# A change to a kernel

A Trainium2 kernel in Tile. Each change is traced through the code before it is run; then its result is given, and at the end why.

## The inputs

From the reference program:

~~~python
kernel_name = 'mk_hybrid_d1_jaxref_r4_4eb8dd'
~~~

The reference program's inputs, by name, type and shape:

~~~text
L0_attn_a_x: float32 [4, 1024, 256]
L0_attn_a_Wq: float32 [256, 256]
L0_attn_a_Wk: float32 [256, 256]
L0_attn_a_Wv: float32 [256, 256]
L0_attn_a_Wo: float32 [256, 256]
L0_attn_b_w_qkv: float32 [768, 256]
L0_attn_b_w_fc: float32 [256, 256]
L0_attn_b_b_fc: float32 [256]
L0_attn_b_gamma: float32 [256]
L0_attn_b_beta: float32 [256]
L0_ffn_norm_scale: float32 [256]
L0_ffn_gate_w: float32 [256, 8]
L0_ffn_gate_b: float32 [8]
L0_ffn_mlp1_w: float32 [8, 256, 1024]
L0_ffn_mlp1_b: float32 [8, 1024]
L0_ffn_mlp2_w: float32 [8, 512, 256]
L0_ffn_mlp2_b: float32 [8, 256]
~~~

## The kernel

This version passes the check below. Parts that the changes do not touch are left out, as marked.

~~~python
from contextlib import ExitStack
import concourse.bass as bass
import concourse.tile as tile
from concourse import mybir
from concourse.masks import make_identity
from concourse._compat import with_exitstack
F32 = mybir.dt.float32
F32R = mybir.dt.float32r
BF16 = mybir.dt.bfloat16
I32 = mybir.dt.int32
AF = mybir.ActivationFunctionType
ALU = mybir.AluOpType
AX = mybir.AxisListType
ET = mybir.EngineType
PSUM = bass.MemoryType.PSUM
DRAM = bass.MemoryType.DRAM
P = 128
EPS = 1e-5
MASKED = -(2.0**100)
D = 256
KC = 2
E = 8
I = 512
NI = I // P
RB = 2
BLK = RB * P
META = 5
ROW = D + META
BATCH_REGS = 4
class Lanes:
    def __init__(self):
        self.lanes = {}
    def add(self, lane, gen, parts, slots):
        self.lanes.setdefault(lane, []).append([gen, parts / slots, 0.0])
    def slot(self):
        for tasks in list(self.lanes.values()):
            if tasks:
                tasks[0][2] += tasks[0][1]
                while tasks and tasks[0][2] >= 1.0:
                    tasks[0][2] -= 1.0
                    if next(tasks[0][0], "end") == "end":
                        tasks.pop(0)
    def finish(self, lane):
        for gen, _, _ in self.lanes.pop(lane, []):
            for _ in gen:
                pass
    def busy(self):
        return any(self.lanes.values())
class Net:
    ROUTE_PARTS = 60
    def __init__(self, ctx, tc, T, args):
# ... lines 52 to 58 left out
        self.const = const = ctx.enter_context(tc.tile_pool(name="const", bufs=1))
        self.dram = ctx.enter_context(tc.tile_pool(name="dram", bufs=1, space=DRAM))
        ident = self.ident = const.tile([P, P], F32, tag="ident", name="ident")
        make_identity(nc, ident)
        self.neghalf = const.tile([P, 8], F32, tag="neghalf", name="neghalf")
        nc.gpsimd.memset(self.neghalf, -0.5)
    def moe_setup(self, early):
        nc, const, dram, T = self.nc, self.const, self.dram, self.T
        a = self.args
        self.ones_h = const.tile([P, P], BF16, tag="ones_h", name="ones_h")
        nc.gpsimd.memset(self.ones_h, 1.0)
        self.before_h = const.tile([P, P], BF16, tag="before_h", name="before_h")
# ... lines 71 to 75 left out
        self.rank = const.tile([P, E], F32, tag="rank", name="rank")
# ... lines 77 to 80 left out
        self.region = const.tile([P, E], F32, tag="region", name="region")
# ... lines 82 to 85 left out
        self.dest = const.tile([P, T // P], I32, tag="dest", name="dest")
        nc.gpsimd.iota(self.dest, pattern=[[P, T // P]], base=0, channel_multiplier=1)
        self.blk = const.tile([P, 1], F32, tag="blk", name="blk")
# ... lines 89 to 92 left out
        self.upto = const.tile([P, E, E], F32, tag="upto", name="upto")
# ... lines 94 to 98 left out
        self.ns = const.tile([P, KC], F32, tag="ns", name="ns_sb")
        nc.scalar.dma_start(out=self.ns, in_=a["norm_scale"])
        self.gw = const.tile([P, KC, E], F32, tag="gw", name="gw_sb")
# ... lines 102 to 105 left out
        self.gb = const.tile([P, E], F32, tag="gb", name="gb_sb")
        nc.scalar.dma_start(out=self.gb, in_=a["gate_b"].partition_broadcast(P))
        self.pads = dram.tile([BLK, ROW], F32, tag="pads", name="pads")
        pad = early.tile([P, RB, ROW], F32, tag="pad", name="pad")
        nc.gpsimd.memset(pad, 0.0)
        nc.gpsimd.iota(pad[:, :, D : D + 1].bitcast(I32), pattern=[[0, RB], [0, 1]], base=T, channel_multiplier=1)
        nc.scalar.dma_start(out=self.pads.rearrange("(p j) c -> p j c", j=RB), in_=pad)
        self.slots = {}
        self.acc = {"1": dram.tile([T, D], F32, tag="acc1", name="acc1"), "2": a["out"].rearrange("b s d -> (b s) d")}
        for r in "12":
            self.slots[r] = dram.tile([E * (self.CAP + BLK) + BLK, ROW], F32, tag=f"slots{r}", name=f"slots{r}")
            nc.scalar.dma_start(
                out=self.slots[r][E * (self.CAP + BLK) :, :].rearrange("(p j) c -> p j c", j=RB), in_=pad
            )
        self.w1s = dram.tile([E, P, 2, KC, 2 * I], F32R, tag="w1s", name="w1s")
        self.w2s = dram.tile([E, P, 2, NI, D], F32R, tag="w2s", name="w2s")
        self.b1 = const.tile([P, E, 2, NI], F32, tag="b1", name="b1_sb")
        self.b2s = dram.tile([2, E, D], F32R, tag="b2s", name="b2s")
        self.w1, self.w2 = [], []
        self.base = None
    PREP_PARTS = 3 * 6 * E + 1
    def moe_prep(self, pool):
# ... lines 128 to 130 left out
        b2 = pool.tile([E, D], F32, tag="p_raw", bufs=2, name="b2_raw")
        nc.gpsimd.dma_start(out=b2, in_=a["b2"])
        b2h = pool.tile([E, 2, D], F32R, tag="p_hl", bufs=2, name="b2h")
# ... lines 134 to 149 left out
        for at in range(len(pieces) + 1):
            if at < len(pieces):
                raws.append(pool.tile([P, 2 * D], F32, tag="p_raw", bufs=2, name=f"w_raw_{at}"))
                nc.sync.dma_start(out=raws[at], in_=pieces[at][0])
                yield
            if at:
                raw, dst = raws[at - 1], pieces[at - 1][1]
                hl = pool.tile([P, 2, 2 * D], F32R, tag="p_hl", bufs=2, name=f"w_hl_{at - 1}")
# ... lines 158 to 162 left out
    def route_start(self, r, pool):
        self.base = pool.tile([P, E], F32, tag="r_base", bufs=2, name=f"base_{r}_s")
        self.nc.vector.tensor_copy(self.base, self.region)
    def route(self, r, tt, xt, pool, ps, ps_tag, alone=False):
        nc = self.nc
        nm = f"{r}_{tt}"
        NS = 4
        def small(tag, shape, dt=F32, **k):
            return pool.tile([P] + shape, dt, tag=f"r_{tag}", name=f"{tag}_{nm}", **k)
# ... lines 172 to 186 left out
        for _ in range(4):
# ... lines 188 to 195 left out
        def normalised(i, eng):
            out = pay[:, i, 0:D]
            if eng is nc.vector:
                eng.tensor_scalar(out, xt[:, i, :], rs[:, 1, i : i + 1], nmr[:, 1, i : i + 1], ALU.mult, ALU.add)
            else:
                eng.activation(out, xt[:, i, :], AF.Identity, bias=nmr[:, 1, i : i + 1], scale=rs[:, 1, i : i + 1])
        def number():
            nc.vector.tensor_copy(
                pay[:, :, D : D + 1].bitcast(I32), self.dest[:, tt * NS : (tt + 1) * NS].unsqueeze(2)
            )
        def residual():
            for i in range(NS):
                nc.scalar.activation(
                    xt[:, i, :], xt[:, i, :], AF.Identity, bias=nmr[:, 0, i : i + 1], scale=rp[:, i : i + 1]
                )
                yield
            t0 = tt * NS * P
            nc.sync.dma_start(
                out=self.acc[r][t0 : t0 + NS * P, :].rearrange("(n p) d -> p n d", p=P), in_=xt
            )
        def logits(i):
            for kc in range(KC):
                nc.tensor.matmul(
                    pg[:, i, :], uT[:, kc, i * P : (i + 1) * P], self.gw[:, kc, :],
                    start=(kc == 0), stop=(kc == KC - 1),
                )
        if alone:
            pg = ps.tile([P, NS, E], F32, tag=ps_tag, name=f"pg_{nm}")
            for i in range(NS):
                normalised(i, (nc.vector, nc.scalar)[i % 2])
            for i in range(NS):
                pt = ps.tile([P, KC, P], F32, tag=ps_tag, name=f"ptu_{nm}_{i}")
# ... lines 228 to 232 left out
        else:
# ... lines 234 to 238 left out
            for kc in range(KC):
                pt = ps.tile([P, NS, P], F32, tag=ps_tag, name=f"ptu_{nm}_{kc}")
# ... lines 241 to 246 left out
            pg = ps.tile([P, NS, E], F32, tag=ps_tag, name=f"pg_{nm}")
            for i in range(NS):
                logits(i)
        def over(v):
            return v.to_broadcast([P, NS, E])
# ... lines 252 to 286 left out
        pr = ps.tile([P, NS + 1, E], F32, tag=ps_tag, name=f"pr_{nm}")
# ... lines 288 to 297 left out
        at = small("at", [NS, E])
# ... lines 299 to 312 left out
        for k in range(2):
            for i in range(NS):
                s = nc.gpsimd.indirect_dma_start(
                    out=self.slots[r], out_offset=bass.IndirectOffsetOnAxis(ap=row[:, k, i : i + 1], axis=0),
                    in_=pay[:, i, :], in_offset=None,
                )
# ... lines 319 to 321 left out
    def table(self, r, pool, ps, ps_tag, tabi, tabe):
        nc = self.nc
        def small(tag, shape, dt=F32):
            return pool.tile([P] + shape, dt, tag=f"t_{tag}", name=f"t_{tag}_{r}")
        endi = small("endi", [E], I32)
        nc.vector.tensor_copy(endi, self.base)
        regs = nc.values_load_multi_w_load_instructions(
            endi[0:1, :], engines=[ET.SP], min_val=0, max_val=E * (self.CAP + BLK) - BLK,
            skip_runtime_bounds_check_because="an expert's region has a block more than it can be given",
        )[1]
        for e in range(E):
            s = nc.sync.dma_start(out=self.slots[r][bass.ds(regs[e], BLK), :], in_=self.pads)
            self.tc.declare_no_dep(s.ins, group=f"sl{r}", reason="rows that no token has")
            self.tc.add_to_no_dep_group(f"sl{r}", s.ins)
# ... lines 336 to 358 left out
        pe = ps.tile([P, P], F32, tag=ps_tag, name=f"pe_tab_{r}")
        nc.tensor.matmul(pe, rank.to_broadcast([P, P]), self.ident, start=True, stop=True)
        nc.vector.tensor_copy(tabe, pe[:, : self.NBLK])
        pt = ps.tile([1, 2, P], F32, tag=ps_tag, name=f"pt_tab_{r}")
# ... lines 363 to 369 left out
    def expert_weights(self, ctx):
        n = len(self.w1)
        pool = ctx.enter_context(self.tc.tile_pool(name=f"w{n}", bufs=1, side="right"))
        self.w1.append(pool.tile([P, 2, KC, 2 * I], F32R, tag="w1", name=f"w1_{n}"))
        self.w2.append(pool.tile([P, 2, NI, D], F32R, tag="w2", name=f"w2_{n}"))
    def first_weights(self):
        for w, src in ((self.w1, self.w1s), (self.w2, self.w2s)):
            for t in w:
                self.load_weights(t, src[0:1])
    def load_weights(self, into, src):
        self.nc.sync.dma_start(
            out=into.rearrange("p h k n -> p (h k n)").bitcast(F32),
            in_=src.rearrange("a p h k n -> p (a h k n)").bitcast(F32),
        )
    def experts(self, ctx, r, tabi, tabe):
        nc, tc = self.nc, self.tc
        c1 = ctx.enter_context(tc.tile_pool(name=f"e{r}_1", bufs=1))
        p2 = ctx.enter_context(tc.tile_pool(name=f"e{r}_2", bufs=2))
        p4 = ctx.enter_context(tc.tile_pool(name=f"e{r}_4", bufs=4))
        ps_h = ctx.enter_context(tc.tile_pool(name=f"e{r}_ph", bufs=4, space=PSUM))
        ps_t = ctx.enter_context(tc.tile_pool(name=f"e{r}_pt", bufs=2, space=PSUM))
        ps_y = ctx.enter_context(tc.tile_pool(name=f"e{r}_py", bufs=2, space=PSUM))
        b2 = c1.tile([2, E, D], F32R, tag="b2", name=f"b2_{r}")
        nc.sync.dma_start(out=b2.bitcast(F32), in_=self.b2s.bitcast(F32))
        ones = c1.tile([2, P], F32R, tag="ones", name=f"ones_{r}")
        ones_f = c1.tile([2, P], F32, tag="ones_f", name=f"ones_f_{r}")
        nc.gpsimd.memset(ones_f, 1.0)
        nc.vector.tensor_copy(ones, ones_f)
        NH = NI // 2
        st = [dict() for _ in range(self.NBLK)]
        regs = {}
        def load_regs(i, name, row, engines, hi):
            if i % BATCH_REGS == 0:
                n = min(BATCH_REGS, self.NBLK - i)
                regs[name] = nc.values_load_multi_w_load_instructions(
                    tabi[0:1, row, i : i + n], engines=engines, min_val=0, max_val=hi,
                    skip_runtime_bounds_check_because="the table is made with this bound",
                )[1]
            return regs[name][i % BATCH_REGS]
        def load(i):
            s = st[i]
            row = load_regs(i, "row", 1, [ET.SP], E * (self.CAP + BLK))
            s["x"] = p4.tile([P, RB, ROW], F32, tag="x", bufs=8, name=f"x_{r}_{i}")
            nc.sync.dma_start(
                out=s["x"], in_=self.slots[r][bass.ds(row, BLK), :].rearrange("(p j) c -> p j c", j=RB)
            )
        def load_w(i, layer):
            into, src = ((self.w1, self.w1s), (self.w2, self.w2s))[layer]
            e = load_regs(i, f"e_sp{layer}", 0, [ET.SP], E - 1)
            new = load_regs(i, f"new{layer}", 2, [ET.SP], E - 1)
            with tc.If(new > 0):
                self.load_weights(into[i % 2], src[bass.ds(e, 1)])
        def transpose_x(i):
            s = st[i]
            pt = s["pt"] = ps_t.tile([P, KC, BLK], F32, tag="xT", name=f"pxT_{r}_{i}")
            for kc in range(KC):
                for j in range(RB):
                    nc.tensor.transpose(
                        pt[:, kc, j * P : (j + 1) * P], s["x"][:, j, kc * P : (kc + 1) * P], self.ident
                    )
        def split_x(i):
            s = st[i]
            pt = s["pt"]
            xT = s["xT"] = p2.tile([P, 2, KC, BLK], F32R, tag="xT", name=f"xT_{r}_{i}")
            for kc in range(KC):
                nc.scalar.activation(xT[:, 0, kc], pt[:, kc], AF.Copy, scale=self.ns[:, kc : kc + 1])
            for kc in range(KC):
# ... lines 437 to 439 left out
                )
            e_dve = load_regs(i, "e_dve", 0, [ET.DVE], E - 1)
            s["b1"] = p2.tile([P, 2, NI], F32, tag="b1", name=f"b1_{r}_{i}")
            nc.vector.tensor_copy(s["b1"], self.b1[:, bass.ds(e_dve, 1)].rearrange("p a g n -> p (a g) n"))
            w = s["w"] = p4.tile([P, RB, 2], F32, tag="w", name=f"w_{r}_{i}")
# ... lines 445 to 447 left out
        def layer1(i, hf, g):
            s = st[i]
            w1 = self.w1[i % 2]
            ph = s["ph", hf, g] = ps_h.tile([P, NH, BLK], F32, tag="h", name=f"ph_{r}_{i}_{hf}{g}")
            for n in range(NH):
                c = g * I + (hf * NH + n) * P
                todo = [(hw, hx, kc) for hw, hx in ((0, 0), (1, 0), (0, 1)) for kc in range(KC)]
                for m, (hw, hx, kc) in enumerate(todo):
                    nc.tensor.matmul(
                        ph[:, n, :], w1[:, hw, kc, c : c + P], s["xT"][:, hx, kc, :],
                        start=(m == 0), stop=(m == len(todo) - 1),
                    )
        def bias(i, hf, g):
            s = st[i]
            if g == 0:
                s["gl", hf] = p2.tile([P, 2, NH, BLK], F32, tag="gl", name=f"gl_{r}_{i}_{hf}")
            gl, ph = s["gl", hf], s["ph", hf, g]
            for n in range(NH):
                b1 = s["b1"][:, g, hf * NH + n : hf * NH + n + 1]
                if g == 0:
                    nc.vector.tensor_scalar(gl[:, g, n, :], ph[:, n, :], b1, 7.0, ALU.add, ALU.min)
                else:
                    nc.vector.tensor_scalar(gl[:, g, n, :], ph[:, n, :], b1, -6.0, ALU.add, ALU.max)
        def gate(i, hf):
            s = st[i]
            gl = s["gl", hf]
            sig = s["sig", hf] = p2.tile([P, NH, BLK], F32, tag="sig", name=f"sig_{r}_{i}_{hf}")
            nc.scalar.activation(sig, gl[:, 0], AF.Sigmoid, scale=1.702)
            nc.gpsimd.tensor_tensor(sig, gl[:, 0], sig, ALU.mult)
        def hidden(i, hf):
            s = st[i]
            gl = s["gl", hf]
            nc.vector.scalar_tensor_tensor(gl[:, 1], gl[:, 1], 8.0, s["sig", hf], ALU.min, ALU.mult)
        def split_h(i, hf):
            s = st[i]
            gl = s["gl", hf]
            hT = s["hT", hf] = p2.tile([P, 2, NH, BLK], F32R, tag=f"hT{hf}", name=f"hT_{r}_{i}_{hf}")
            nc.scalar.copy(hT[:, 0], gl[:, 1])
            nc.vector.tensor_tensor(hT[:, 1], gl[:, 1], hT[:, 0].bitcast(F32), ALU.subtract)
        def layer2(i):
            s = st[i]
            e = load_regs(i, "e_pe", 0, [ET.PE], E - 1)
            py = s["py"] = [ps_y.tile([P, D], F32, tag="y", name=f"py_{r}_{i}_{j}") for j in range(RB)]
            for j in range(RB):
# ... lines 492 to 502 left out
        def weigh(i):
            s = st[i]
            s["y"] = [p4.tile([P, D], F32, tag="y", name=f"y_{r}_{i}_{j}") for j in range(RB)]
            for j in range(RB):
                nc.scalar.activation(s["y"][j], s["py"][j], AF.Copy, scale=s["w"][:, j, 0:1])
        def store(i):
            s = st[i]
            for j in range(RB):
                d = nc.gpsimd.indirect_dma_start(
                    out=self.acc[r],
                    out_offset=bass.IndirectOffsetOnAxis(ap=s["x"][:, j, D : D + 1].bitcast(I32), axis=0),
                    in_=s["y"][j], in_offset=None, compute_op=ALU.add, bounds_check=self.T - 1, oob_is_err=False,
                )
                tc.declare_no_dep(d.ins, group=f"y{r}_{i}", reason="different rows of one block")
                tc.add_to_no_dep_group(f"y{r}_{i}", d.ins)
            st[i] = None
        AHEAD = 6
        def go(lo, hi):
            for i in range(lo, min(lo + AHEAD, hi)):
                load(i)
                if i == lo + 2:
                    for j in range(lo, lo + 2):
                        load_w(j, 0)
                        load_w(j, 1)
            for s in range(lo - 2, hi + 2):
                if lo + AHEAD <= s + AHEAD < hi:
                    load(s + AHEAD)
                up, now, prev = lo <= s + 2 < hi, lo <= s + 1 < hi, lo <= s < hi
                if up:
# ... lines 532 to 563 left out
        USUAL = self.USUAL
        n_all = nc.values_load_multi_w_load_instructions(
            tabi[0:1, 0, self.NBLK : self.NBLK + 1], engines=list(mybir.ALL_ENGINES), min_val=0, max_val=self.NBLK,
            skip_runtime_bounds_check_because="no more blocks can be needed",
        )[1][0]
        with tc.manual_schedule(engines={ET.PE, ET.DVE, ET.Activation}):
            go(0, USUAL)
            with tc.If(n_all > USUAL):
                go(USUAL, self.NBLK)
    def attention_a(self, ctx, first, done, background, freed, last):
        nc, tc, a = self.nc, self.tc, self.args
        B, S, H, DK = 4, 1024, 16, 16
        HPG, NG, TB, NS = 4, 4, 512, 4
        NH, NT = S // TB, S // P
        def pool(name, bufs, **k):
            return ctx.enter_context(tc.tile_pool(name=name, bufs=bufs, **k))
# ... lines 580 to 584 left out
        ps_s = pool("a_ps_s", 3, space=PSUM)
        ps_x = pool("a_ps_x", 4, space=PSUM)
        ps_v = pool("a_ps_v", 1, space=PSUM)
        xs, res = {}, {}
        def load_x(into, tag, b, h):
            into[b, h] = (first if into is xs else p2).tile([P, NS, D], F32, tag=tag, bufs=2, name=f"{tag}_{b}_{h}")
            nc.sync.dma_start(
                out=into[b, h], in_=a["x"][b, h * TB : (h + 1) * TB, :].rearrange("(n p) d -> p n d", p=P)
            )
        w, raw = {}, {}
        def load_w(name):
            w[name] = (wp if name == "wo" else first).tile([P, 2, KC, D], F32R, tag=name, name=f"{name}_sb")
            raw[name] = pe.tile([P, KC, D], F32, tag="es", name=f"{name}_raw")
            nc.scalar.dma_start(out=raw[name], in_=a[name])
        def split_w(name):
            nc.scalar.copy(w[name][:, 0], raw[name])
            nc.gpsimd.tensor_tensor(w[name][:, 1], raw[name], w[name][:, 0].bitcast(F32), ALU.subtract)
        ROWS, MX, ALL = 64, 48, 52
        K_SLOTS, Q_SLOTS = 3, 4
        k_slots, q_slots = [], []
        zero = wp.tile([P, TB], F32, tag="zero", name="zero")
        kone = wp.tile([P, 2], F32, tag="kone", name="kone")
        def make_kone():
            for hh in range(2):
                nc.vector.tensor_reduce(
                    out=kone[:, hh : hh + 1],
                    in_=self.ident.rearrange("p (a c) -> p a c", a=2)[:, :, MX + 2 * hh : MX + 2 * hh + 2],
                    axis=AX.XY, op=ALU.add,
                )
        def make_k():
            i = len(k_slots)
            k_slots.append(wp.tile([P, 2, S], F32R, tag=f"k{i}", name=f"kp{i}"))
            for hh in range(2):
                nc.scalar.activation(
                    k_slots[i][:, hh, :].rearrange("p (h t) -> p h t", h=NH),
                    zero.unsqueeze(1).to_broadcast([P, NH, TB]), AF.Identity, bias=kone[:, hh : hh + 1],
                )
        def make_q(copy):
            i = len(q_slots)
            q_slots.append(wp.tile([P, 4, TB], F32R, tag=f"q{i}", name=f"qp{i}"))
            copy(q_slots[i], zero.unsqueeze(1).to_broadcast([P, 4, TB]))
        v_augs = []
        def make_v():
            i = len(v_augs)
            v = wp.tile([P, NT, H * (DK + 1) + 16], F32, tag=f"v_aug{i}", name=f"v_aug{i}")
            nc.gpsimd.memset(v, 1.0)
            v_augs.append(v)
        mask = wp.tile([P, P], BF16, tag="mask", name="mask")
        ident_h = wp.tile([P, P], BF16, tag="ident_h", name="ident_h")
        def make_mask():
            nc.gpsimd.memset(mask, 0.0)
            nc.gpsimd.affine_select(
                out=mask, in_=mask, compare_op=ALU.is_ge, fill=MASKED, base=0,
                pattern=[[-1, P]], channel_multiplier=1,
            )
            nc.vector.tensor_copy(ident_h, self.ident)
        scratch = {}
        o_tok = {}
        nm_dram = self.dram.tile([B * NG * NH, 8, TB], F32R, tag="nm_dram", name="nm_dram")
        def split(dst, src, nm, how, scale=1.0):
            if how == "fast":
                nc.scalar.activation(dst[:, 0], src, AF.Copy, scale=scale)
                nc.vector.scalar_tensor_tensor(
                    dst[:, 1], src, scale, dst[:, 0].bitcast(F32), ALU.mult, ALU.subtract
                )
                return
            via = p2.tile([P, TB], F32, tag="via", name=f"via_{nm}")
            nc.scalar.activation(via, src, AF.Copy, scale=scale)
            (nc.scalar.copy if how == "scalar" else nc.vector.tensor_copy)(dst[:, 0], via)
            nc.gpsimd.tensor_tensor(dst[:, 1], via, dst[:, 0].bitcast(F32), ALU.subtract)
        def passes(out, lhsT, rhs, stride):
            todo = [(l, r, kc) for l, r in ((0, 0), (1, 0), (0, 1)) for kc in range(KC)]
            for n, (l, r, kc) in enumerate(todo):
                nc.tensor.matmul(out, lhsT(l, kc), rhs(r, kc), start=(n == 0), stop=(n == len(todo) - 1))
                if n % stride == stride - 1:
                    yield
        xTs = {}
        def norm(b, h):
            xb = xs[b, h]
            nm = f"a{b}_{h}"
            st = p2.tile([P, NS, 6], F32, tag="st", name=f"st_{nm}")
            mv = p2.tile([P, NS, 2], F32, tag="mv", name=f"mv_{nm}")
            for i in range(NS):
                bn = nc.vector.bn_stats(st[:, i, :], xb[:, i, :])
                if b:
                    tc.keep_in_program_order(bn)
                yield
            for i in range(NS):
                nc.vector.bn_aggr(mv[:, i, :], st[:, i, :])
            rs = p2.tile([P, NS], F32, tag="rs", name=f"rs_{nm}")
            nc.vector.tensor_scalar(rs, mv[:, :, 1], EPS, None, ALU.add)
            nc.gpsimd.tensor_tensor(rs, rs, self.neghalf[:, :NS], ALU.pow)
            for _ in range(3):
                yield
            for i in range(NS):
                nc.vector.tensor_scalar(
                    xb[:, i, :], xb[:, i, :], mv[:, i, 0:1], rs[:, i : i + 1], ALU.subtract, ALU.mult
                )
                yield
        NORM = 2 * NS + 3
        def turn(b, h, how):
            xn = xs.pop((b, h))
            nm = f"a{b}_{h}"
            xT = xTs[b, h] = p2.tile([P, 2, KC, TB], F32R, tag="xT", name=f"xT_{nm}")
            for kc in range(KC):
                pt = ps_x.tile([P, NS, P], F32, tag="x", name=f"pt_{nm}_{kc}")
                for i in range(NS):
                    nc.tensor.transpose(pt[:, i, :], xn[:, i, kc * P : (kc + 1) * P], self.ident)
                split(xT[:, :, kc, :], pt.rearrange("p n t -> p (n t)"), f"x{nm}_{kc}", how)
                yield
        def project(b, h, j, mc, how):
# ... lines 696 to 698 left out
            pp = ps_x.tile([P, TB], F32, tag="x", name=f"pp_{nm}")
# ... lines 700 to 702 left out
            sg = first.tile([P, 2, TB], F32R, tag="sg", bufs=2, name=f"sg_{nm}")
            split(sg, pp, f"s{nm}", how, DK**-0.5 if j else 1.0)
            for l in range(2):
# ... lines 706 to 710 left out
                )
        def prepare(b):
            for h in range(NH):
                yield from norm(b, h)
            yield
            yield
            for h in range(NH):
                yield from turn(b, h, "")
                if b + 1 < B:
                    load_x(xs, "x", b + 1, h)
                for j in range(2):
                    for mc in range(2):
                        yield from project(b, h, j, mc, "")
        def prepare_v(b, h):
            xT = xTs.pop((b, h))
            nm = f"a{b}_{h}"
            for i2 in range(NS // 2):
                pv = ps_x.tile([P, 2, D], F32, tag="x", name=f"pv_{nm}_{i2}")
# ... lines 729 to 739 left out
        def load_k(n, h=None, queue=None):
            b, g = divmod(n, NG)
            t = slice(0, S) if h is None else slice(h * TB, h * TB + TB)
            src = scratch[b][0, g * HPG : (g + 1) * HPG, :, t].rearrange("(hh par) r t -> par r hh t", par=2)
            for par in range(2):
                for at, r0, n_r in ((0, 0, 2 * DK), (2 * DK, 0, DK)):
                    (queue or nc.sync).dma_start(
                        out=k_slots[n % K_SLOTS][ROWS * par + at : ROWS * par + at + n_r, :, t].bitcast(F32),
                        in_=src[par, r0 : r0 + n_r].bitcast(F32),
                    )
# ... lines 750 to 762 left out
        MAXIMA = (11, 27)
        def maxima(u, b, g, half):
            q, k = q_slots[u % Q_SLOTS], k_slots[(b * NG + g) % K_SLOTS]
            mx = p2.tile([P, NS, 2, 2], F32, tag="mx", name=f"mx_{u}")
            if half:
                first = p2.tile([P, NS, 2, 2], F32, tag="first", name=f"first_{u}")
            left = MAXIMA[half]
            for q4 in range(NS):
                n = (q4 + 1) * P
                qs = slice(q4 * P, (q4 + 1) * P)
                for par in range(2):
                    for hh in range(2):
                        if half:
                            pm = ps_x.tile([P, TB], F32, tag="x", name=f"pm_{u}_{q4}_{par}{hh}_0")
# ... lines 777 to 784 left out
                        if at == 0:
                            pd = ps_x.tile([P, pack, TB // pack], F32, tag="x", name=f"pm_{u}_{q4}_{par}{hh}_1")
# ... lines 787 to 805 left out
            nm2 = p2.tile([P, 4, 2, NS], F32R, tag="nm2", name=f"nm2_{u}")
# ... lines 807 to 813 left out
        def spread_maxima(u, b, g, half, nm2):
            q = q_slots[u % Q_SLOTS]
            ready.add(u)
            pn = ps_x.tile([8 * NS, P], F32, tag="x", name=f"pn_{u}")
            nc.tensor.transpose(pn, nm2.rearrange("p j l n -> p (j l n)").bitcast(F32), self.ident)
            nmT = p2.tile([8 * NS, P], F32R, tag="nmT", name=f"nmT_{u}")
# ... lines 820 to 831 left out
        def scores(u, b, g, half, kb, j):
            q, k = q_slots[u % Q_SLOTS], k_slots[(b * NG + g) % K_SLOTS]
            hh, par = divmod(j, 2)
            q0 = half * TB
            diag = kb * P >= q0
            lo = kb * P - q0 if diag else 0
            pack = max(TB // (TB - lo), 1) if lo >= TB // 2 else 1
            at = j % pack
            if at == 0:
                packed[:] = [
                    pool.tile([P, pack, TB // pack], F32, tag=tag, name=f"{nm}_{u}_{kb}_{j}")[:, :, : TB - lo]
                    for pool, tag, nm in ((ps_s, "s", "sc"), (pe, "es", "es"))
                ]
            sc, es = packed
            nc.tensor.matmul(
                sc[:, at, :], k[:, hh, kb * P : (kb + 1) * P], q[:, 2 * par + hh, lo:], start=True, stop=True
            )
            if at == pack - 1:
                nc.scalar.activation(es, sc, AF.Exp)
                if diag:
                    nc.gpsimd.affine_select(
                        out=es[:, :, :P], in_=es[:, :, :P], compare_op=ALU.is_ge,
                        fill=0.0, base=0, pattern=[[0, pack], [1, P]], channel_multiplier=-1,
                    )
            return es[:, at, :]
        def values(u, b, g, half, kb, es):
            if kb == 0:
                avs[u] = ps_v.tile([P, TB], F32, tag="v", name=f"av_{u}")
# ... lines 860 to 867 left out
            if kb == nkb - 1:
                oT = p2.tile([P, TB], F32, tag="oT", name=f"oT_{u}")
                nc.scalar.copy(oT, avs.pop(u))
                after.append(lambda: normalise(u, b, g, half, oT))
        def normalise(u, b, g, half, oT):
            po = ps_x.tile([P, NS, HPG, 32], F32, tag="x", name=f"po_{u}")
# ... lines 874 to 877 left out
            rden = p2.tile([P, NS, HPG], F32, tag="rden", name=f"rden_{u}")
            nc.vector.reciprocal(rden, po[:, :, :, DK])
            gd = HPG * DK
            if g == 0:
                o_tok[b, half] = p2.tile([P, NS, D], F32, tag="o_tok", name=f"o_tok_{b}_{half}")
# ... lines 883 to 886 left out
            if g == NG - 1:
                side.add("finish", finish(b, half), 17, 40 if b < B - 1 else 6)
        def finish(b, half):
            nm = f"o{b}_{half}"
            for _ in range(4):
                yield
            oT = p2.tile([P, 2, KC, TB], F32R, tag="xT", name=f"oT2_{nm}")
            for kc in range(KC):
                pt = ps_x.tile([P, NS, P], F32, tag="x", name=f"pt_{nm}_{kc}")
                for i in range(NS):
                    nc.tensor.transpose(
                        pt[:, i, :], o_tok[b, half][:, i, kc * P : (kc + 1) * P], self.ident
                    )
                split(oT[:, :, kc, :], pt.rearrange("p n t -> p (n t)"), f"{nm}_{kc}", "fast" if b == B - 1 else "")
                yield
            for _ in range(2):
                yield
            for i2 in range(NS // 2):
                py = ps_x.tile([P, 2, D], F32, tag="x", name=f"py_{nm}_{i2}")
                for i in range(2):
                    t = 2 * i2 + i
                    yield from passes(
                        py[:, i, :], lambda l, kc: oT[:, l, kc, t * P : (t + 1) * P],
                        lambda r, kc: w["wo"][:, r, kc, :], 3,
                    )
                x2 = res[b, half][:, 2 * i2 : 2 * i2 + 2, :]
                nc.vector.tensor_tensor(x2, py, x2, ALU.add)
            side.add(
                "route", done(b, half, res.pop((b, half)), ps_x), self.ROUTE_PARTS,
                (HPG * STEPS // NH - 8) if b < B - 1 else 26,
            )
            yield
        units = [(b, g, h) for b in range(B) for g in range(NG) for h in range(NH)]
        units[-2], units[-3] = units[-3], units[-2]
        UB = NG * NH
        STEPS = UB * NS * 3 // 2
        SLOT_AT = 33
        side = Lanes()
        LEAD = 40
        after = []
        def flush():
            now, after[:] = after[:], []
            for f in now:
                f()
# ... lines 931 to 934 left out
        def ahead(n):
            nonlocal made
            while made < n and next(chunks, "end") != "end":
                made += 1
        for b in range(B):
            scratch[b] = self.dram.tile([2, H, ALL - DK, S], F32R, tag=f"qk{b}", name=f"qk_{b}")
        def zero_rows(b, queue):
            for h in range(NH):
                queue.dma_start(
                    out=scratch[b][1, :, 2 * DK :, h * TB : (h + 1) * TB].rearrange("h r t -> r h t").bitcast(F32),
                    in_=zero[0 : ALL - 3 * DK, :].unsqueeze(1).to_broadcast([ALL - 3 * DK, H, TB]),
                )
        def run(*gens):
            for gen in gens:
                for _ in gen:
                    pass
        def start():
            for h in range(NH):
# ... lines 953 to 959 left out
            zero_rows(0, nc.scalar)
            run(norm(0, 0))
            for name in ("wk", "wq"):
                split_w(name)
# ... lines 964 to 967 left out
            for j in range(2):
                run(project(0, 0, j, 0, "fast"))
            run(norm(0, 1))
            load_k(0, 0)
            load_q(0)
# ... lines 973 to 996 left out
        step = 0
        with tc.manual_schedule(engines={ET.PE, ET.DVE, ET.Activation}):
            with tc.manual_schedule():
                start()
            side.add("prepare", prepare_v(0, 1), 8, 8)
            for u, unit in enumerate(units):
                b, g, half = unit
# ... lines 1004 to 1013 left out
                for kb in range(NS * (half + 1)):
# ... lines 1015 to 1018 left out
                    if at == (2 if b else 10) and b + 1 < B:
                        zero_rows(b + 1, nc.gpsimd)
                        side.add("prepare", prepare(b + 1), NH * (NORM + 14) + 2, HPG * (SLOT_AT - at) - 2)
                    if at == SLOT_AT and b + 1 < B:
                        side.finish("prepare")
                        load_k(NG * (b + 1))
                        load_q(UB * (b + 1))
                        for h in range(NH):
                            side.add("prepare", prepare_v(b + 1, h), 8, HPG * (STEPS - SLOT_AT) // NH - 1)
                    if at == SLOT_AT and b == 0:
                        side.add("background", *background())
                    if at == 0 and b:
                        side.finish("prepare")
                    if at == 0 and b == B - 1:
                        side.finish("background")
                        freed()
                    now, after[:] = after[:], []
                    es = []
                    for j in range(HPG):
                        es.append(scores(u, *unit, kb, j))
                        if j % 2:
                            t = step + j / HPG
                            ahead(min(int(sum(MAXIMA) * t / (3 * NS)) + LEAD, 7 * t + 14))
                        side.slot()
                    for f in now:
                        f()
                    late.append((u, *unit, kb, es))
                    if len(late) > 2:
                        values(*late.pop(0))
                    step += 1
            while late:
                values(*late.pop(0))
            while after:
                flush()
            side.finish("finish")
            side.finish("route")
            last(ps_x)
    def attention_b(self, head, tail, source, done, closed, last):
        nc, tc, a = self.nc, self.tc, self.args
        B, S = 4, 1024
        TB, NS = 512, 4
        NH = S // TB
        def pool(ctx, name, bufs, **k):
            return ctx.enter_context(tc.tile_pool(name=name, bufs=bufs, **k))
        wp = pool(tail, "b_w", 1)
        px = pool(tail, "b_x", 7)
        pt1 = pool(tail, "b_t", 2)
        ph = pool(head, "b_h", 2, side="right")
        ps_s = pool(tail, "b_ps_s", 2, space=PSUM)
        ps_x = pool(tail, "b_ps_x", 3, space=PSUM)
        ps_z = pool(tail, "b_ps_z", 1, space=PSUM)
        m = ph.tile([P, 2, KC, D], F32R, tag="m", bufs=1, name="b_m")
        w2 = ph.tile([P, KC, D], F32, tag="w2", bufs=1, name="b_w2")
        ones = ph.tile([P, P], F32, tag="ones", bufs=1, name="b_ones")
        vecs = {}
        def weights():
            qkv = ph.tile([P, 3 * KC, D], F32, tag="xT", name="b_qkv")
            nc.sync.dma_start(out=qkv, in_=a["wqkv"])
            fc = ph.tile([P, KC, D], F32, tag="qT", name="b_fc_w")
            nc.sync.dma_start(out=fc, in_=a["wfc"])
            for name in ("b_fc", "gamma", "beta"):
                vecs[name] = wp.tile([P, D], F32, tag=name, name=f"{name}_sb")
                nc.sync.dma_start(out=vecs[name], in_=a[name].partition_broadcast(P))
            nc.gpsimd.memset(ones, 1.0)
            for n, (l, r) in enumerate(((qkv[:, 0:KC], qkv[:, KC : 2 * KC]), (qkv[:, 2 * KC :], fc))):
                pw = ps_x.tile([P, KC, D], F32, tag="x", name=f"pw_{n}")
                for dc in range(KC):
                    for ec in range(KC):
                        nc.tensor.matmul(
                            pw[:, dc, :], l[:, ec, dc * P : (dc + 1) * P], r[:, ec, :],
                            start=(ec == 0), stop=(ec == KC - 1),
                        )
                if n == 0:
                    split(m, pw, "m", D**-0.5)
                else:
                    nc.scalar.copy(w2, pw)
        def split(dst, src, nm, scale=1.0):
            nc.scalar.activation(dst[:, 0], src, AF.Copy, scale=scale)
            nc.vector.scalar_tensor_tensor(
                dst[:, 1], src, scale, dst[:, 0].bitcast(F32), ALU.mult, ALU.subtract
            )
        def passes(out, lhsT, rhs, stride):
            todo = [(l, r, kc) for l, r in ((0, 0), (1, 0), (0, 1)) for kc in range(KC)]
            for n, (l, r, kc) in enumerate(todo):
                nc.tensor.matmul(out, lhsT(l, kc), rhs(r, kc), start=(n == 0), stop=(n == len(todo) - 1))
                if n % stride == stride - 1:
                    yield
        def stats(x, nm):
            st = pt1.tile([P, NS, 6], F32, tag="st", name=f"st_{nm}")
            mv = pt1.tile([P, NS, 2], F32, tag="mv", name=f"mv_{nm}")
            for i in range(NS):
                nc.vector.bn_stats(st[:, i, :], x[:, i, :])
            for i in range(NS):
                nc.vector.bn_aggr(mv[:, i, :], st[:, i, :])
            rs = px.tile([P, NS], F32, tag="rs", name=f"rs_{nm}")
            nc.vector.tensor_scalar(rs, mv[:, :, 1], EPS, None, ALU.add)
            nc.gpsimd.tensor_tensor(rs, rs, self.neghalf[:, :NS], ALU.pow)
            nmr = px.tile([P, NS], F32, tag="nmr", name=f"nmr_{nm}")
            nc.vector.scalar_tensor_tensor(nmr, mv[:, :, 0], -1.0, rs, ALU.mult, ALU.mult)
            return rs, nmr
        def scaled(dst, src, rs, nmr):
            for i in range(NS):
                nc.scalar.activation(
                    dst[:, i, :], src[:, i, :], AF.Identity, bias=nmr[:, i : i + 1], scale=rs[:, i : i + 1]
                )
        xs, xbs, xTs, qTs, zs, sums, norms = {}, {}, {}, {}, {}, {}, {}
        def bcast(v):
            return v.unsqueeze(1).to_broadcast([P, NS, D])
        def load(b, h):
            x = xs[b, h] = px.tile([P, NS, D], F32, tag="x", name=f"b_x_{b}_{h}")
            source(b, h, x)
        def norm(b, h):
            nm = f"b{b}_{h}"
            x = xs[b, h]
            norms[b, h] = stats(x, nm)
            xb = xbs[b, h] = px.tile([P, NS, D], F32, tag="xb", bufs=3, name=f"xb_{nm}")
            scaled(xb, x, *norms[b, h])
        def turn(b, h):
            nm = f"b{b}_{h}"
            xb = xbs.pop((b, h))
            if h == 0:
                xTs[b] = ph.tile([P, 2, KC, S], F32R, tag="xT", name=f"xT_b{b}")
            for kc in range(KC):
                pt = ps_x.tile([P, NS, P], F32, tag="x", name=f"pt_{nm}_{kc}")
                for i in range(NS):
                    nc.tensor.transpose(pt[:, i, :], xb[:, i, kc * P : (kc + 1) * P], self.ident)
                split(xTs[b][:, :, kc, h * TB : (h + 1) * TB], pt.rearrange("p n t -> p (n t)"), f"x{nm}_{kc}")
                yield
            if h == 0:
                sums[b] = ps_z.tile([P, D], F32, tag="z", name=f"pxs_{b}")
            for i in range(NS):
                nc.tensor.matmul(
                    sums[b], ones, xb[:, i, :], start=(h == 0 and i == 0), stop=(h == NH - 1 and i == NS - 1)
                )
        def project(b, h):
            qT = qTs[b, h] = ph.tile([P, 2, KC, TB], F32R, tag="qT", name=f"qT_b{b}_{h}")
            t = slice(h * TB, (h + 1) * TB)
            for mc in range(KC):
                pp = ps_x.tile([P, TB], F32, tag="x", name=f"pp_b{b}_{h}_{mc}")
                yield from passes(
                    pp, lambda l, kc: m[:, l, kc, mc * P : (mc + 1) * P], lambda r, kc: xTs[b][:, r, kc, t], 3
                )
                split(qT[:, :, mc, :], pp, f"qb{b}_{h}_{mc}")
        def values(b):
            xsum = ph.tile([P, D], F32, tag="xsum", name=f"xsum_{b}")
            nc.scalar.copy(xsum, sums.pop(b))
            yield
            pc = ps_x.tile([P, KC, P], F32, tag="x", name=f"pxc_{b}")
            for kc in range(KC):
                nc.tensor.transpose(pc[:, kc, :], xsum[:, kc * P : (kc + 1) * P], self.ident)
            xcol = ph.tile([P, KC, P], F32, tag="xcol", name=f"xcol_{b}")
            nc.scalar.copy(xcol, pc)
            yield
            pz = ps_z.tile([P, D], F32, tag="z", name=f"pz_{b}")
            for kc in range(KC):
                nc.tensor.matmul(pz, xcol[:, kc, :], w2[:, kc, :], start=(kc == 0), stop=(kc == KC - 1))
            zs[b] = pt1.tile([P, D], F32, tag="zs", name=f"zs_{b}")
            nc.scalar.copy(zs[b], pz)
            yield
        def prepare(b):
            for h in range(NH):
                yield from turn(b, h)
                if h == 0:
                    norm(b, 1)
                    yield
                if b + 1 < B:
                    load(b + 1, h)
            for h in range(NH):
                yield from project(b, h)
            yield from values(b)
            if b + 1 < B:
                norm(b + 1, 0)
        PREPARE = NH * (2 + 4) + 1 + 3
        def scores(b, h):
            den = pt1.tile([P, NS], F32, tag="den", name=f"den_{b}_{h}")
            for i in range(NS):
                sc = ps_s.tile([P, S], F32, tag="s", name=f"sc_{b}_{h}_{i}")
                for kh in range(NH):
                    t = slice(kh * TB, (kh + 1) * TB)
                    yield from passes(
                        sc[:, t], lambda l, kc: qTs[b, h][:, l, kc, i * P : (i + 1) * P], lambda r, kc: xTs[b][:, r, kc, t], 3
                    )
                nmax = pt1.tile([P, 1], F32, tag="nmax", name=f"nmax_{b}_{h}_{i}")
                nc.vector.tensor_reduce(out=nmax, in_=sc, axis=AX.X, op=ALU.max, negate=True)
                nc.scalar.activation(sc, sc, AF.Exp, bias=nmax, accum_out=den[:, i : i + 1])
            rsum = pt1.tile([P, NS], F32, tag="rsum", name=f"rsum_{b}_{h}")
            nc.vector.reciprocal(rsum, den)
            nc.vector.tensor_tensor(rsum, rsum, den, ALU.mult)
            side.add(f"finish{h}", finish(b, h, rsum), 6 + self.ROUTE_PARTS, slots)
        def finish(b, h, rsum):
            x = xs.pop((b, h))
            xb = px.tile([P, NS, D], F32, tag="xb", bufs=3, name=f"h_{b}_{h}")
            scaled(xb, x, *norms.pop((b, h)))
            nc.gpsimd.tensor_tensor(xb, xb, bcast(vecs["b_fc"]), ALU.add)
            yield
            for i in range(NS):
                nc.vector.scalar_tensor_tensor(
                    xb[:, i, :], zs[b], rsum[:, i : i + 1], xb[:, i, :], ALU.mult, ALU.add
                )
                if i % 2:
                    yield
            rs, nmr = stats(xb, f"h{b}_{h}")
            yield
            scaled(xb, xb, rs, nmr)
            nc.gpsimd.tensor_tensor(xb, xb, bcast(vecs["gamma"]), ALU.mult)
            nc.gpsimd.tensor_tensor(x, x, bcast(vecs["beta"]), ALU.add)
            yield
            nc.vector.tensor_tensor(x, x, xb, ALU.add)
            yield
            yield from done(b, h, x, ps_x)
        side = Lanes()
        slots = 4 * NS * NH
        with tc.manual_schedule(engines={ET.PE}):
            for h in range(NH):
                load(0, h)
            norm(0, 0)
            weights()
            for _ in prepare(0):
                pass
            for b in range(B):
                if b + 1 < B:
                    side.add("prepare", prepare(b + 1), PREPARE, slots - 2)
                for h in range(NH):
                    for _ in scores(b, h):
                        side.slot()
                side.finish("prepare")
            head.close()
            closed()
            while side.busy():
                side.slot()
            last(ps_x)
@with_exitstack
def hybrid_block_kernel(
    ctx: ExitStack, tc, x, wq, wk, wv, wo, wqkv, wfc, b_fc, gamma, beta, norm_scale, gate_w, gate_b, w1, b1, w2, b2, out
):
    nc = tc.nc
    B, S, _ = x.shape
    TB = 512
    NH = S // TB
    net = Net(
        ctx, tc, B * S,
        dict(
            x=x, wq=wq, wk=wk, wv=wv, wo=wo, wqkv=wqkv, wfc=wfc, b_fc=b_fc, gamma=gamma, beta=beta,
            norm_scale=norm_scale, gate_w=gate_w, gate_b=gate_b, w1=w1, b1=b1, w2=w2, b2=b2, out=out,
        ),
    )
    tabi = [net.const.tile([1, 3, net.NBLK + 1], I32, tag=f"tabi{r}", name=f"tabi_{r}") for r in "12"]
    tabe = [net.const.tile([P, net.NBLK], F32, tag=f"tabe{r}", name=f"tabe_{r}") for r in "12"]
    def rows(t, b, h):
        t0 = b * S + h * TB
        return t[t0 : t0 + TB].rearrange("(n p) d -> p n d", p=P)
    with ExitStack() as c:
        first = ExitStack()
        fp = first.enter_context(tc.tile_pool(name="a_first", bufs=1, side="right"))
        net.moe_setup(fp)
        rp = c.enter_context(tc.tile_pool(name="rt1", bufs=1))
        net.route_start("1", rp)
        def freed():
            first.close()
            net.expert_weights(ctx)
            net.first_weights()
        net.attention_a(
            c, fp, lambda b, h, t, ps: net.route("1", b * NH + h, t, rp, ps, "x", (b, h) == (B - 1, NH - 1)),
            lambda: (net.moe_prep(fp), net.PREP_PARTS, 4 * 96), freed,
            lambda ps: net.table("1", rp, ps, "x", tabi[0], tabe[0]),
        )
    net.expert_weights(ctx)
    with ExitStack() as c:
        net.experts(c, "1", tabi[0], tabe[0])
    head = ExitStack()
    with ExitStack() as c:
        rp = c.enter_context(tc.tile_pool(name="rt2", bufs=2))
        net.route_start("2", rp)
        net.attention_b(
            head, c, lambda b, h, t: nc.sync.dma_start(out=t, in_=rows(net.acc["1"], b, h)),
            lambda b, h, t, ps: net.route("2", b * NH + h, t, rp, ps, "x", (b, h) == (B - 1, NH - 1)),
            net.first_weights,
            lambda ps: net.table("2", rp, ps, "x", tabi[1], tabe[1]),
        )
    with ExitStack() as c:
        net.experts(c, "2", tabi[1], tabe[1])
def _laid_out(inputs):
    import numpy as np
    a = {k.removeprefix("L0_"): np.asarray(v) for k, v in inputs.items()}
    def chunked(w):
        return w.reshape(-1, P, w.shape[1]).transpose(1, 0, 2)
    E, D, F = a["ffn_mlp1_w"].shape
    NI = F // 2 // P
    w1 = a["ffn_mlp1_w"].reshape(E, D // P, P, F // 2, 2).transpose(0, 2, 1, 4, 3).reshape(E, P, D // P, F)
    b1 = a["ffn_mlp1_b"].reshape(E, NI, P, 2).transpose(2, 0, 3, 1)
    w2 = a["ffn_mlp2_w"].reshape(E, NI, P, D).transpose(0, 2, 1, 3)
    laid = {
        "x": a["attn_a_x"],
        "wq": chunked(a["attn_a_Wq"].T),
        "wk": chunked(a["attn_a_Wk"].T),
        "wv": chunked(a["attn_a_Wv"].T),
        "wo": chunked(a["attn_a_Wo"].T),
        "wqkv": chunked(a["attn_b_w_qkv"]),
        "wfc": chunked(a["attn_b_w_fc"].T),
        "b_fc": a["attn_b_b_fc"],
        "gamma": a["attn_b_gamma"],
        "beta": a["attn_b_beta"],
        "norm_scale": a["ffn_norm_scale"].reshape(-1, P).T,
        "gate_w": chunked(a["ffn_gate_w"]),
        "gate_b": a["ffn_gate_b"],
        "w1": w1,
        "b1": b1,
        "w2": w2,
        "b2": a["ffn_mlp2_b"],
    }
    return {k: np.ascontiguousarray(v) for k, v in laid.items()}
def kernel(**inputs):
    import concourse.bacc as _bacc
    from concourse.bass_utils import run_bass_kernel_spmd as _run
    nc = _bacc.Bacc("TRN2", target_bir_lowering=False, num_devices=1)
    arrays, args = {}, []
    for name, a in _laid_out(inputs).items():
        arrays[f"in_{name}_dram"] = a
        args.append(
            nc.dram_tensor(
                f"in_{name}_dram", a.shape, mybir.dt.from_np(a.dtype), kind="ExternalInput"
            ).ap()
        )
    shape = arrays["in_x_dram"].shape
    args.append(nc.dram_tensor("out_0_dram", shape, F32, kind="ExternalOutput").ap())
    with tile.TileContext(nc) as tc:
        hybrid_block_kernel(tc, *args)
    r = _run(nc, [arrays], core_ids=[0])
    return r.results[0]["out_0_dram"]
~~~

## The check

Each version is built for the chip and then run in the instruction-level simulator with its race detector on. The run must end, and the outputs must be finite and agree with the reference within bounds. A version can fail by a data race, a semaphore race, a deadlock, NaN or inf, wrong values, a read of memory that it has not written, or a refusal by the build. The simulator fills memory that was never written with NaN and refuses most reads of bytes that still belong to an earlier tile. Tile gives a tile its slot at its first write; tiles of one tag take their slots in the order in which the code first writes them, while other ready work may be reordered; a deadlock over slots is found when the kernel is built.

## Change 1, to the kernel above

~~~diff
--- before.py
+++ after.py
@@ -1228,7 +1228,7 @@
             yield from done(b, h, x, ps_x)
         side = Lanes()
         slots = 4 * NS * NH
-        with tc.manual_schedule(engines={ET.PE}):
+        with tc.manual_schedule(engines={ET.PE, ET.DVE, ET.Activation}):
             for h in range(NH):
                 load(0, h)
             norm(0, 0)
~~~

### Trace

1. The diff has one hunk, in `attention_b`. `with tc.manual_schedule(engines={ET.PE}):` becomes `{ET.PE, ET.DVE, ET.Activation}`. No operand, shape, tag or pool changes. What changes is the freedom of VectorE and ScalarE instructions inside the block, which now issue in the order the code writes them. Tags to check are those whose tiles those two engines write or release, among them `xT`, `qT`, `xb`, `zs`, `rs`/`nmr`, and PSUM tags `s` (2), `x` (3), `z` (1).

2. General rule for the check. Data dependences always point backwards in code order, so they cannot cycle. Slots can: if a tile's first write precedes in code order the last reader of the tile whose slot it needs, an in-order engine stands at that write. `manual_schedule` now makes ScalarE and VectorE issue in code order, so whatever is emitted behind the write stands too.

3. Easy tags. `st`, `mv`, `nmax` and `den` are consumed close to their writes; `rsum` ends early in `finish`. `xb` has 3 slots: one from `norm`, and one from each of the two `finish` lanes. `zs` has 2: `zs[0]` ends about slot 35, and `zs[2]` comes near slot 60. `xT` has 2: `xT[2]` is written in batch 1, after `scores(0,1)` finished with `xT[0]`. `z` alternates `sums`, `xsum` copy, `pz`, copy. These close in code order.

4. Tag `x` in `px`, 7 slots, is filled by sync DMA, which is not ordered by the new argument. `load(3,1)` is the eighth tile and may wait for `x(0,0)`, but its first consumer is `norm(3,1)` in a later batch. This closes.

5. Tag `qT`: `ph` has `bufs=2`. Tiles in order: `fc`, `qT(0,0)`, `qT(0,1)`, `qT(1,0)`, `qT(1,1)`. `fc` is released after `weights()`. So `qT(1,0)` needs the slot of `qT(0,0)`, and `qT(1,1)` that of `qT(0,1)`. The first write is the ScalarE `nc.scalar.activation(dst[:, 0], ...)` in `split(qT[:, :, mc, :], pp, ...)`.

6. Timing of `prepare(1)`: `PREPARE` = 2·6+1+3 = 16 over `slots - 2` = 30, so 0.533 parts per slot. `scores` yields 4·2·2 = 16 times per half: slots 1-16 are `scores(0,0)`, 17-32 `scores(0,1)`. Parts: 1-2 turn half 0; 3 sums and `norm(1,1)`; 4-5 turn half 1; 6-7 the `pp` matmuls of `project(1,0)`, mc 0; 8 its split plus mc 1; 9; 10 split and the start of `project(1,1)`; 11; 12 the first split into `qT(1,1)`.

7. Does part 8 bite? Fifteen increments sum nominally to 8, so it lands at slot 15 or 16. At slot 15 only three matmuls of `scores(0,0)` remain; PE reaches them after three `pp` matmuls in a second PSUM tile, with no finish lane active yet. Either way `qT(0,0)` is released. Closed.

8. Part 12 needs 12/0.533 = 22.5, hence slot 23. That is the seventh yield of `scores(0,1)`: i=1, kh=1, first three matmuls. `qT(0,1)` is still read by `lambda l, kc: qTs[b, h][:, l, kc, i * P : (i + 1) * P]` for the rest of i=1 and for i=2 and i=3, through slot 32. So the ScalarE split stands waiting for a release that follows the i=3 matmuls.

9. Can PE reach i=3 while ScalarE stands? `sc` has 2 slots: i=0 in one, i=1 in the other. The i=0 exp, emitted after slot 20, precedes the split, so i=2 gets a slot. i=3 needs the slot of i=1, released after `nc.scalar.activation(sc, sc, AF.Exp, bias=nmax, ...)` for i=1. That exp is emitted after slot 24, behind the standing split. Its `nmax` is also behind the split's second instruction on VectorE.

10. The cycle closes: split of `qT(1,1)` → release of `qT(0,1)` → PE i=3 matmuls → release of `sc` i=1 → exp i=1 → ScalarE order → the split. With only PE ordered, the exp and `nmax` of i=1 could pass the waiting split, which breaks this cycle. PE may halt even sooner on the `x` PSUM tag, as `pp` tiles remain held.

11. `route` is partly left out, and so are `table` and other parts; none of them can free `qT(0,1)` or give `sc` a third slot. No address, value or semaphore is altered otherwise, so no competing fault appears. The cycle is in the emitted order and holds on every schedule; slot deadlocks are found at build. The forecast is a deadlock in batch 0 of `attention_b`.

Verdict before the run: it deadlocks (chance of passing: 5 in 100).

### Result

The version deadlocked.

~~~text
DeadlockException: Deadlock detected!
Tile b_x_3_1_16703 (needed by I-16704, InstDMACopy from kernel.py::1293) is waiting for a slot of tag 'x' of pool 'b_x' (bufs=7); all of that tag's slots are held by b_x_0_0_15929, b_x_0_1_15931, b_x_1_0_16017, b_x_1_1_16037, b_x_2_0_16179, b_x_2_1_16215, b_x_3_0_16628.
Tile qT_b1_1_16294 (needed by I-16338, InstActivation from kernel.py::1096) is waiting for a slot of tag 'qT' of pool 'b_h' (bufs=2); all of that tag's slots are held by qT_b0_1_16058, qT_b1_0_16217.
Tile sc_0_1_3_16390 (needed by I-16391, InstMatmult from kernel.py::1103) is waiting for a slot of tag 's' of pool 'b_ps_s' (bufs=2); all of that tag's slots are held by sc_0_1_1_16316, sc_0_1_2_16352.
If the tiles on a line above must be live at the same time, raise bufs= for their tag or give some of them another tag.
  line 1344, in kernel: with tile.TileContext(nc) as tc:
~~~

## Trying a fix

Steps 8 and 9 found it: the message's `qT_b1_1` waits behind `qT_b0_1` and `qT_b1_0` (`bufs=2`), and `sc_0_1_3` behind `sc_0_1_1`. `b_x_3_1` only waits downstream. A third `qT` slot, declared at both uses, keeps the ordered engines.

~~~diff
--- before.py
+++ after.py
@@ -1075,5 +1075,5 @@
             qkv = ph.tile([P, 3 * KC, D], F32, tag="xT", name="b_qkv")
             nc.sync.dma_start(out=qkv, in_=a["wqkv"])
-            fc = ph.tile([P, KC, D], F32, tag="qT", name="b_fc_w")
+            fc = ph.tile([P, KC, D], F32, tag="qT", bufs=3, name="b_fc_w")
             nc.sync.dma_start(out=fc, in_=a["wfc"])
             for name in ("b_fc", "gamma", "beta"):
@@ -1152,5 +1152,5 @@
                 )
         def project(b, h):
-            qT = qTs[b, h] = ph.tile([P, 2, KC, TB], F32R, tag="qT", name=f"qT_b{b}_{h}")
+            qT = qTs[b, h] = ph.tile([P, 2, KC, TB], F32R, tag="qT", bufs=3, name=f"qT_b{b}_{h}")
             t = slice(h * TB, (h + 1) * TB)
             for mc in range(KC):
~~~

`qT(1,0)` takes the slot of `fc`, and `qT(1,1)` that of `qT(0,0)`, whose last matmul comes at slot 16, before slot 23; later batches repeat this. The cost is 8 KiB per partition, and the printed tiles seem to leave room. The remaining risk is a hidden cycle on PSUM tag `x`, where `prepare` and two `route` lanes likely hold one tile each of three. Passing is likely. Chance of passing: 82 in 100.

The patched version passed the check.

The run confirms that a third `qT` slot breaks the cycle with all three engines still in the argument, and that the pool fits; it was not run on a chip. The patch cures the fault and gives up only 8 KiB per partition. A third `sc` slot would not fit, since tags `s`, `x` and `z` fill the eight PSUM banks. Moving `project(b + 1, 1)` behind `scores(b, 1)` would also put the write to `qT(b + 1, 1)` after the last reader of `qT(b, 1)`, but gives up their interleaving; no run shows it. The forecast's remark on the `route` lanes guessed at left-out lines.

## Why change 1 failed

The rule, from the code and message: on an ordered engine, a slot wait placed before the work that leads to that slot's release closes a cycle. Before the change, `{ET.PE}` left ScalarE and VectorE free, so the exp and `nmax` could pass the waiting split.

On a chip. The build stops while the instructions are being ordered, so no program exists and nothing reaches a chip.

The trace in hindsight. Steps 8 to 10 decided the case and hold. Recounts agree: 16/30 = 0.533 and part 12 at slot 23.

The result settles step 7: `qT_b1_0` did get its slot. It settles step 9: `sc_0_1_2` did get one too. It also settles step 10's doubt that PE "may halt even sooner on the `x` PSUM tag": PE stopped at `sc_0_1_3`. Step 4's wait for `b_x_3_1` does appear in the message, but no part of the traced cycle depends on it. The patched version adds only a slot for `qT` and passes, so no second deadlock lay behind the first, neither on tag `x` nor in the left-out lines of `route` and `table` that step 11 had to judge.

To carry over. When a change adds engines to `manual_schedule`, take each tile that needs a slot used before, find the last reader of the tile that held it, and check whether that reader is, or depends on, work that stands on any ordered engine behind an instruction that needs the new tile, counting interleaved generator parts by slot.
